# A change to a kernel

A Trainium2 kernel in raw Bass. Each change is traced through the code before it is run; then its result is given, and at the end why.

## The inputs

From the reference program:

~~~python
kernel_name = 'mk_hybrid_d1_jaxref_r8_fc5d6f'
~~~

The reference program's inputs, by name, type and shape:

~~~text
L0_attn_a_x: float32 [1, 2048, 128]
L0_attn_a_adaptive_scale: float32 [16]
L0_attn_a_Wq: float32 [1024, 128]
L0_attn_a_bq: float32 [1024]
L0_attn_a_Wk: float32 [1024, 128]
L0_attn_a_bk: float32 [1024]
L0_attn_a_Wv: float32 [1024, 128]
L0_attn_a_bv: float32 [1024]
L0_attn_a_Wo: float32 [128, 1024]
L0_attn_a_bo: float32 [128]
L0_attn_a_gamma: float32 [128]
L0_attn_a_beta: float32 [128]
L0_attn_b_w_aq: float32 [128, 8, 128]
L0_attn_b_w_ak: float32 [128, 8, 128]
L0_attn_b_w_av: float32 [128, 8, 128]
L0_attn_b_w_ao: float32 [8, 128, 128]
L0_ffn_W1: float32 [128, 512]
L0_ffn_b1: float32 [512]
L0_ffn_W2: float32 [512, 128]
L0_ffn_b2: float32 [128]
~~~

## The kernel

This version passes the check below. Parts that the changes do not touch are left out, as marked.

~~~python
from contextlib import ExitStack
import numpy as np
import concourse.bass as bass
from concourse import mybir
F32 = mybir.dt.float32
F32R = mybir.dt.float32r
F16 = mybir.dt.float16
I32 = mybir.dt.int32
ALU = mybir.AluOpType
ACT = mybir.ActivationFunctionType
X_AXIS = mybir.AxisListType.X
P = 128
T = 2048
D = 128
TILES = T // P
BLK = 512
BLOCKS = T // BLK
BT = BLK // P
EPS = 1e-5
HA, DA = 16, 64
SCALE_A = DA ** -0.5
ITER_A = HA // 2
UNITS_A = 2 * BLOCKS
STEPS_A = TILES // 2
G_A = UNITS_A * STEPS_A
# ... lines 26 to 33 stand in the diff
V1_AT = 2
V2_AT = V1_AT + DA
VCOL = V2_AT + DA
HB, DB = 8, 128
V1B_AT = 2
# ... lines 39 to 45 left out
SLOTS_B = 4
# ... lines 47 to 52 left out
ROW_UNIT = 2.0 ** 15
LIFT_B = float(np.log(2.0 ** 4))
OUT_A = 3 * HB
SCALES_B = 3 * HB + 1
def steps_b(qb):
    return BT * (qb + 1)
# ... lines 59 to 70 stand in the diff
        items += [("turned",)] if step == 3 else [("output",)] if step == 7 else []
    if not (last and hs == 1) and qb < 3 and step in HEAD_STEPS:
        part = HEAD_STEPS.index(step)
        items += [("project", 2 * qb + part)] if qb < 2 else [("values", part)]
    return items
# ... lines 76 to 83 left out
def plan_items_b():
    names = {"P": "project", "V": "values"}
    counts, items = {}, {}
    for qb, steps in enumerate(PLAN_B):
        for step, words in enumerate(steps):
# ... lines 89 to 105 left out
def ring_items_b(ul, step, first, last):
    hs, qb = divmod(ul, BLOCKS)
    items = []
    for item in ITEMS_OF_PLAN_B[qb, step]:
# ... lines 110 to 112 left out
        if item[0] in ("turned", "output") and first and ul == 0:
# ... lines 114 to 119 left out
    hs, qb = divmod(ul, BLOCKS)
    return (hs + (target < qb)) * BLOCKS + target
def count_items(items_of, units, steps_of, last=False):
    return sum(len(items_of(ul, s, False, last)) for ul in range(units) for s in range(steps_of(ul)))
# ... lines 124 to 126 left out
ROWS_LEAD = BLOCKS + 16
# ... lines 128 to 135 left out
def number_items_a():
    table, n = {}, LEAD_A
    for it in range(ITER_A):
        for ul in range(UNITS_A):
            for step in range(STEPS_A):
                items = ring_items_a(ul, step, it == 0, it == ITER_A - 1)
# ... lines 142 to 145 left out
ITEMS_A = number_items_a()
# ... lines 147 to 151 left out
PLACES_B = [(it, ul, step) for it in range(ITER_B) for ul in range(UNITS_B) for step in range(steps_b(ul % BLOCKS))]
def number_items_b():
    items_at, rows_of, values_of, n = {}, {0: ROWS_LEAD_B, 1: LEAD_B - 1}, {0: VALUES_AT[BLOCKS - 1]}, LEAD_B
    for g, (it, ul, step) in enumerate(PLACES_B):
        items_at[g] = []
        for item in ring_items_b(ul, step, it == 0, it == ITER_B - 1):
# ... lines 158 to 164 left out
ITEMS_B, ROWS_OF_B, VALUES_OF_B, END_B = number_items_b()
# ... lines 166 to 174 left out
    it, ul, step = PLACES_B[g - delay]
    return [(it * 2 + ul // BLOCKS, n, item[1]) for n, item in ITEMS_B[g - delay] if item[0] == "project"]
def build(nc, x, adaptive_scale, Wq, bq, Wk, bk, Wv, bv, Wo, bo, gamma, beta,
          w_aq, w_ak, w_av, w_ao, W1, b1, W2, b2, rope_cos, rope_sin, out):
    ctx = ExitStack()
    with ctx:
        def sb(name, shape, dt=F32):
            return ctx.enter_context(nc.sbuf_tensor(name, shape, dt))
        def pb(name, shape):
            return ctx.enter_context(nc.psum_tensor(name, shape, F32))
        def sem(name):
            return ctx.enter_context(nc.semaphore(name))
# ... lines 187 to 204 left out
        WOH = sb("WOH", [P, 8, D], F16)
        WOL = sb("WOL", [P, 8, D], F16)
# ... lines 207 to 210 left out
        HS = sb("HS", [P, BLOCKS, BLK], F16)
        LS = sb("LS", [P, BLOCKS, BLK], F16)
# ... lines 213 to 223 left out
        lifts = sb("lifts", [P, HA])
# ... lines 225 to 232 left out
        rowmask = sb("rowmask", [BT, BT, P])
# ... lines 234 to 253 left out
        vdown = sb("vdown", [P, 1])
        KH16, KL16, QH16, QL16 = ([sb(f"{name}16_{i}", [P, T], F16) for i in range(2)]
                                  for name in ("KH", "KL", "QH", "QL"))
        mask_ident = sb("mask_ident", [P, P], F16)
        later_keys = sb("later_keys", [P, P], F16)
# ... lines 259 to 264 stand in the diff
        braw = F[0:HA, 1, 0:P]
        sraw = F[:, 1, P:P + HA]
        WH, WL = (SHARED[:, i * HA * WCOL // 2:(i + 1) * HA * WCOL // 2].bitcast(F16).rearrange(
            "p (h c) -> p h c", c=WCOL) for i in range(2))
        QKB = SHARED[:, HA * WCOL:HA * WCOL + HA]
# ... lines 270 to 272 left out
        XH, XL = XNT[:, 0:T // 2].bitcast(F16), XNT[:, T // 2:T].bitcast(F16)
# ... lines 274 to 279 left out
        PA = PAB[:, 0:half_ab].bitcast(F16).rearrange("p (s q) -> p s q", s=SLOTS_A)
        PB = PAB[:, half_ab:2 * half_ab].bitcast(F16).rearrange("p (s q) -> p s q", s=SLOTS_A)
# ... lines 282 to 286 left out
        PAH = PBUF[:, 0:2 * BLK].bitcast(F16).rearrange("p (s q) -> p s q", s=SLOTS_B)
        PAL = PBUF[:, 2 * BLK:4 * BLK].bitcast(F16).rearrange("p (s q) -> p s q", s=SLOTS_B)
# ... lines 289 to 296 left out
        ST = [pb(f"ST{i}", [P, 2 * BLK]) for i in range(2)]
        RING = [pb(f"RING{i}", [P, BLK]) for i in range(2)]
        OO = pb("OO", [P, 2 * BLK])
        O = [OO[:, 0:BLK], OO[:, BLK:2 * BLK]]
        RING3 = [RING[0], RING[1], O[1]]
        QUARTER = [ST[i // 2][:, (i % 2) * BLK:(i % 2 + 1) * BLK] for i in range(4)]
        SB = [QUARTER[0], QUARTER[1]]
        OB = [(O[0], QUARTER[2]), (O[1], QUARTER[2])]
# ... lines 305 to 343 left out
        vscale_ready = sem("vscale_ready")
        wt_act = sem("wt_act")
        wt_dve = sem("wt_dve")
        ones_set = sem("ones_set")
# ... lines 348 to 353 stand in the diff
        wl_ready = sem("wl_ready")
        wv_high = sem("wv_high")
        wv_ready = sem("wv_ready")
        bv_ready = sem("bv_ready")
# ... lines 358 to 369 left out
        def phase(n):
            s = Phase()
            s.ring_put = sem(f"ring_put_{n}")
            s.ring_taken = sem(f"ring_taken_{n}")
# ... lines 374 to 377 left out
            s.scores = sem(f"scores_{n}")
            s.exps = sem(f"exps_{n}")
# ... lines 380 to 383 left out
        sa, sbb = phase("a"), phase("b")
        def wait(eng, s, value):
            if not isinstance(value, int) or value > 0:
                eng.wait_ge(s, value)
        def move_queries(eng, hs, blk):
            q = slice(blk * BLK, (blk + 1) * BLK)
            high, low = HS[:, blk, :], LS[:, blk, :]
            for dst, src in ((QL16[hs][0:DA, q], high[0:DA, :]), (QL16[hs][DA:P, q], low[0:DA, :]),
                             (QH16[hs][DA:P, q], high[0:DA, :])):
                eng.dma_start(dst, src).then_inc(parts_moved[blk], 16)
        def move_keys(eng, hs, blk, moved):
# ... lines 395 to 401 stand in the diff
        def _(sp):
            xin = x[0].rearrange("(t p) c -> p t c", p=P)
            for b in range(BLOCKS):
                sp.dma_start(X[:, b * BT:(b + 1) * BT, :], xin[:, b * BT:(b + 1) * BT, :]).then_inc(x_in[b], 16)
            sp.dma_start(wqk_raw[0:DA, :, :], Wq.rearrange("(h d) c -> d h c", d=DA)).then_inc(w_in, 16)
            sp.dma_start(wqk_raw[DA:P, :, :], Wk.rearrange("(h d) c -> d h c", d=DA)).then_inc(w_in, 16)
            sp.dma_start(braw[:, 0:DA], bq.rearrange("(h d) -> h d", d=DA)).then_inc(w_in, 16)
            sp.dma_start(braw[:, DA:P], bk.rearrange("(h d) -> h d", d=DA)).then_inc(w_in, 16)
            sp.dma_start(sraw, adaptive_scale.partition_broadcast(P)).then_inc(w_in, 16)
            sp.dma_start(wv_raw, Wv.rearrange("(j p) c -> p j c", p=P)).then_inc(vw_in, 16)
            sp.dma_start(wo_raw, Wo.rearrange("p (j c) -> p j c", c=P)).then_inc(vw_in, 16)
            sp.dma_start(bv_col[:, :], bv.rearrange("(j p) -> p j", p=P), allow_slow_non_contiguous=True
                         ).then_inc(vw_in, 16)
            for dst, src in ((bo_b, bo), (gamma_b, gamma), (beta_b, beta), (b2_b, b2)):
                sp.dma_start(dst[:, :], src.partition_broadcast(P)).then_inc(c_in, 16)
            sp.dma_start(b1c[:, :], b1.rearrange("(j p) -> p j", p=P), allow_slow_non_contiguous=True
                         ).then_inc(fw_in, 16)
            sp.dma_start(W1s[:, :], W1).then_inc(fw_in, 16)
            sp.dma_start(W2s[:, :, :], W2.rearrange("(j p) n -> p j n", p=P)).then_inc(fw_in, 16)
            wait(sp, wt_put, 8)
            sp.dma_start(WQKB[:, :, 0, :], w_aq).then_inc(bweights, 16)
            sp.dma_start(WQKB[:, :, 1, :], w_ak).then_inc(bweights, 16)
# ... lines 424 to 429 stand in the diff
            for blk in range(1, BLOCKS):
# ... lines 431 to 436 stand in the diff
                        wait(sp, sa.scores, head * BLOCKS * STEPS_A)
                        move_keys(sp, (head + 1) % 2, item[1], parts_moved)
                        move_queries(sp, (head + 1) % 2, item[1])
            wait(sp, sa.ring_taken, END_A)
            sp.dma_start(COS, rope_cos).then_inc(bweights, 16)
            sp.dma_start(SIN, rope_sin).then_inc(bweights, 16)
            sp.dma_start(WAO, w_ao.rearrange("h d m -> d h m")).then_inc(bweights, 16)
            oout = out[0].rearrange("(t p) c -> p t c", p=P)
            for b in range(BLOCKS):
                wait(sp, x_ready, BLOCKS + b + 1)
                sp.dma_start(oout[:, b * BT:(b + 1) * BT, :], X[:, b * BT:(b + 1) * BT, :]).then_inc(out_done, 16)
            wait(sp, out_done, 16 * BLOCKS)
        @block.gpsimd
        def _(pool):
            tick = [0]
            def link(ins):
                tick[0] += 1
                ins.then_inc(pchain, 1)
                pool.wait_ge(pchain, tick[0])
            link(pool.memset(ident[:, :], 0.0))
            pool.affine_select(out=ident[:, :], in_=ident[:, :], compare_op=ALU.not_equal, fill=1.0, base=0,
                               pattern=[[-1, P]], channel_multiplier=1).then_inc(consts, 1)
            link(pool.memset(mask_raw, 0.0))
            pool.affine_select(out=mask_raw[:, 0, :], in_=mask_raw[:, 0, :], compare_op=ALU.is_ge, fill=MASKED,
                               base=0, pattern=[[-1, P]], channel_multiplier=1)
            pool.affine_select(out=mask_raw[:, 1, :], in_=mask_raw[:, 1, :], compare_op=ALU.is_ge, fill=MASKED,
                               base=0, pattern=[[1, P]], channel_multiplier=-1).then_inc(consts, 1)
            link(pool.memset(rowmask[:, :, :], 0.0))
# ... lines 465 to 475 stand in the diff
                pool.wait_ge(wh_ready, i + 1)
                pool.tensor_tensor(WL[:, i * 4:i * 4 + 4, 0:P], w_scaled[:, i * 4:i * 4 + 4, :],
                                   WH[:, i * 4:i * 4 + 4, 0:P], ALU.subtract).then_inc(wl_ready, 1)
            pool.wait_ge(vw_in, 48)
            pool.wait_ge(vscale_ready, 2)
            pool.wait_ge(qk_summed, 2)
            pool.tensor_tensor(bv_wide, bv_col[:, :].unsqueeze(2).broadcast_to((P, 8, P)),
                               vup[:, 0:1].unsqueeze(2).broadcast_to((P, 8, P)), ALU.mult).then_inc(bv_ready, 1)
            def p_low(step, g):
                pool.wait_ge(sa.exps, g + 1)
                wait(pool, sa.pv, g - SLOTS_A + 1)
# ... lines 487 to 491 left out
            pool.tensor_tensor(XN[:, :, :], XN[:, :, :], bo_b[:, :].unsqueeze(1).broadcast_to((P, TILES, D)),
                               ALU.add).then_inc(xbo, 1)
            pool.tensor_tensor(X[:, :, :], X[:, :, :], beta_b[:, :].unsqueeze(1).broadcast_to((P, TILES, D)),
                               ALU.add).then_inc(xbo, 1)
# ... lines 496 to 498 left out
            def scale_weights_b(head):
# ... lines 500 to 503 left out
                at = 2 * HB + head
                pool.tensor_tensor(wb_tmp[:, head % 2, 2 * DB:3 * DB], WVB[:, head, :],
                                   b_up[:, at:at + 1].broadcast_to((P, DB)), ALU.mult).then_inc(wb_put, 1)
# ... lines 507 to 520 left out
            def add_b2(r, b):
                pool.wait_ge(xn_ready, (1 + 2 * r) * BLOCKS + b + 1)
                a = X[:, b * BT:(b + 1) * BT, :]
                pool.tensor_tensor(a, a, b2_b[:, :].unsqueeze(1).broadcast_to((P, BT, D)), ALU.add).then_inc(xb2, 1)
            half = DB // 2
            pool.wait_ge(wb_low, 1)
            for part, src in enumerate((WHB, WLB)):
                two = src[:, 0, 0:2 * DB].rearrange("p (a c) -> p a c", c=DB)
                pool.tensor_copy(swapped_b[:, part, :, 0:half], two[:, :, half:DB])
                pool.tensor_copy(swapped_b[:, part, :, half:DB], two[:, :, 0:half]).then_inc(swapped_ready, 1)
            for b in range(BLOCKS):
                add_b2(0, b)
            def rope_sum_b(j, item, f, swap):
                pool.wait_ge(sbb.ring_taken, item + 1)
                pool.tensor_tensor(f, f, swap, ALU.add).then_inc(sbb.rope_summed, 1)
            def low_b(hs, j, index, f):
                q = slice(j // 2 * BLK, (j // 2 + 1) * BLK)
                high, low = ((QH16, QL16), (KH16, KL16))[j % 2]
# ... lines 539 to 549 left out
            for g, (it, ul, step) in enumerate(PLACES_B):
                c0 = max(0, step - BT * (ul % BLOCKS)) * P
                pool.wait_ge(sbb.exps, g + 1)
                wait(pool, sbb.pv, g - SLOTS_B + 1)
# ... lines 554 to 567 left out
        def _(act):
# ... lines 569 to 723 left out
            for g, (it, ul, step) in enumerate(PLACES_B):
# ... lines 725 to 728 left out
                wait(act, p_low_ready_b, g - PR_SLOTS_B + 1)
                act.wait_ge(sbb.scores, g + 1)
                act.activation(PRB[g % PR_SLOTS_B][:, c0:BLK], SB[g % 2][:, c0:BLK], ACT.Exp, scale=scale)
                wait(act, sbb.pv, g - SLOTS_B + 1)
                act.activation(PAH[:, g % SLOTS_B, c0:BLK], SB[g % 2][:, c0:BLK], ACT.Exp, scale=scale
                               ).then_inc(sbb.exps, 1)
# ... lines 735 to 756 left out
        def _(dve):
            tick = [0]
            def link(ins):
                ins.then_inc(chain, 1)
                tick[0] += 1
                dve.wait_ge(chain, tick[0])
# ... lines 763 to 769 left out
            def normalise(n, b, src=X, signal=xn_ready):
                slot = n % SLOTS_LN
                dve.wait_ge(std_ready, n + 1)
                dve.reciprocal(rstd[:, slot, :], std[:, slot, :]).then_inc(rstd_ready, 1)
                dve.wait_ge(rstd_ready, n + 1)
                for i in range(BT):
                    ins = dve.tensor_scalar(XN[:, b * BT + i, :], src[:, b * BT + i, :], meanvar[:, slot, i, 0:1],
                                            rstd[:, slot, i:i + 1], ALU.subtract, ALU.mult)
# ... lines 778 to 783 stand in the diff
            ins.then_inc(zeros_set, 1)
            def scale_and_shift(n):
                slot = n % SLOTS_LN
                dve.wait_ge(std_ready, n + 1)
                dve.reciprocal(rstd[:, slot, :], std[:, slot, :]).then_inc(rstd_ready, 1)
                dve.wait_ge(rstd_ready, n + 1)
                dve.scalar_tensor_tensor(shift[:, slot, :], meanvar[:, slot, :, 0], -1.0, rstd[:, slot, :],
                                         ALU.mult, ALU.mult).then_inc(shift_ready, 1)
# ... lines 792 to 840 left out
            dve.tensor_reduce(vsum[:, :], PR[:, 0, :], X_AXIS, ALU.add).then_inc(vsum_ready, 1)
            def power_of_two():
# ... lines 843 to 846 left out
                dve.tensor_scalar(vup[:, :].bitcast(I32), vexp[:, :].bitcast(I32), -1.0, float(204 << 23),
                                  ALU.mult, ALU.add).then_inc(vscale_ready, 1)
                dve.tensor_scalar(vdown[:, :].bitcast(I32), vexp[:, :].bitcast(I32), 1.0, float(50 << 23),
                                  ALU.mult, ALU.add).then_inc(vscale_ready, 1)
            def low_block(count, b, bank):
                dve.wait_ge(xh_ready, count)
                q = slice(b * BLK, (b + 1) * BLK)
                dve.tensor_tensor(XL[:, q], bank[:, :], XH[:, q], ALU.subtract).then_inc(xnt_ready, 1)
            scale_heads()
            for i in range(4):
                dve.wait_ge(wt_put, i + 1)
                dve.tensor_tensor(w_scaled[:, i * 4:i * 4 + 4, :].rearrange("p h (a c) -> p h a c", c=DA),
                                  QUARTER[i].rearrange("p (h a c) -> p h a c", a=2, c=DA),
                                  qk_table[:, i * 4:i * 4 + 4, :].unsqueeze(3).broadcast_to((P, 4, 2, DA)),
                                  ALU.mult).then_inc(wt_dve, 1)
            power_of_two()
# ... lines 863 to 870 stand in the diff
                                         ALU.add, ALU.subtract).then_inc(sa.ring_taken, 1)
            def take_values_a(hs, half, bank, item):
                dve.wait_ge(sa.ring_put, item + 1)
                vp = VP[:, hs, half * 8:half * 8 + 8, :]
                vf = bank[:, :].rearrange("p (t c) -> p t c", c=DA)
                link(dve.tensor_copy(vp[:, :, V1_AT:V2_AT], vf))
                dve.tensor_tensor(vp[:, :, V2_AT:VCOL], vf, vp[:, :, V1_AT:V2_AT], ALU.subtract
                                  ).then_inc(sa.ring_taken, 1)
            def take_max(s, bank, item, qt, c, width, chunks, last, unit):
                dve.wait_ge(s.ring_put, item + 1)
                dve.reduce_max(maxes[:, qt, c:c + 1], bank[:, 0:width], X_AXIS).then_inc(s.ring_taken, 1)
                if last:
                    dve.wait_ge(s.ring_taken, item + 1)
                    dve.tensor_reduce(negmax[:, :], maxes[:, :, 0:chunks], X_AXIS, ALU.max, negate=True
                                      ).then_inc(s.max_ready, 1)
                    dve.wait_ge(s.max_ready, unit + 1)
            def take_max_a(bank, item, i, unit):
                dve.wait_ge(sa.ring_put, item + 1)
                dve.reduce_max(maxes[:, i // BLOCKS, i % BLOCKS:i % BLOCKS + 1], bank[:, :], X_AXIS
                               ).then_inc(sa.ring_taken, 1)
                if i == 15:
                    dve.wait_ge(sa.ring_taken, item + 1)
                    dve.tensor_reduce(negmax[:, :], maxes[:, :, :], X_AXIS, ALU.max, negate=True
                                      ).then_inc(sa.max_ready, 1)
                    dve.wait_ge(sa.max_ready, unit + 1)
            def take_rows(s, bank, item, dst, lift):
                dve.wait_ge(s.ring_put, item + 1)
# ... lines 898 to 903 stand in the diff
                dve.tensor_tensor(ATL[:, :], bank[:, :], ATH[:, :], ALU.subtract).then_inc(s.ring_taken, 1)
            def take_turned_b(bank, item, head):
                dve.wait_ge(sbb.ring_put, item + 1)
                at = 2 * HB + head
                dve.tensor_scalar(AT[:, :], bank[:, :], b_down[:, at:at + 1], None, ALU.mult
                                  ).then_inc(sbb.ring_taken, 1)
            def sum_squares_b(i):
                dve.wait_ge(b_squared, i + 1)
                src = PBUF[:, i * 8 * DB:(i + 1) * 8 * DB].rearrange("p (h c) -> p h c", c=DB)
                dve.tensor_reduce(b_sums[:, i * 8:(i + 1) * 8], src, X_AXIS, ALU.add).then_inc(b_summed, 1)
            def sum_squares_wo():
                dve.wait_ge(b_squared, 4)
                dve.tensor_reduce(b_sums[:, OUT_A:OUT_A + 1], wo_squares[:, :], X_AXIS, ALU.add).then_inc(b_summed, 1)
# ... lines 917 to 920 left out
            def bound_heads_b(bank, item):
                dve.wait_ge(sa.ring_put, item + 1)
                qk = 2 * HB
                dve.tensor_scalar(b_bound[:, 0:qk], bank[:, 0:qk], 4.0, 1e35, ALU.max, ALU.min)
                dve.tensor_scalar(b_bound[:, qk:SCALES_B], bank[:, qk:SCALES_B], 1e-30, 1e35, ALU.max, ALU.min
                                  ).then_inc(sa.ring_taken, 1)
                dve.wait_ge(sa.ring_taken, item + 1)
            def scale_heads_b(part):
# ... lines 929 to 941 left out
                else:
                    up = b_up[:, 0:2 * HB].rearrange("p (h a) -> p h a", a=2)
                    dve.scalar_tensor_tensor(lifts_b[:, :], up[:, :, 0], LIFT_B * DB, up[:, :, 1], ALU.mult,
                                             ALU.mult).then_inc(b_scaled, 1)
            def take_output_a(bank, item, qb):
                dve.wait_ge(sa.ring_put, item + 1)
                a = XN[:, qb * BT:(qb + 1) * BT, :].rearrange("p a c -> p (a c)")
                dve.scalar_tensor_tensor(a, bank[:, :], b_down[:, OUT_A:OUT_A + 1], a, ALU.mult, ALU.add
                                         ).then_inc(sa.ring_taken, 1)
            def take_output(s, bank, item, acc, qb):
                dve.wait_ge(s.ring_put, item + 1)
                a = acc[:, qb * BT:(qb + 1) * BT, :]
                dve.tensor_tensor(a, a, bank[:, :].rearrange("p (a c) -> p a c", c=D),
                                  ALU.add).then_inc(s.ring_taken, 1)
            def normalise_a(ul, units_done):
                hs, qb = divmod(ul, BLOCKS)
                dve.wait_ge(sa.pv, units_done * STEPS_A)
# ... lines 959 to 970 left out
            for i in range(2):
                dve.wait_ge(wv_high, i + 1)
                dve.scalar_tensor_tensor(WL[:, i * 8:(i + 1) * 8, WV_AT:WCOL],
                                         QUARTER[i].rearrange("p (a c) -> p a c", c=DA), vup[:, 0:1],
                                         WH[:, i * 8:(i + 1) * 8, WV_AT:WCOL], ALU.mult, ALU.subtract
                                         ).then_inc(wv_ready, 1)
            dve.wait_ge(consts, 4)
            for c in range(BLOCKS):
                for qt in range(BT):
                    n = BLOCKS + c * BT + qt
                    take_max_a(RING3[n % 3], n, qt * BLOCKS + c, 0)
                if c == 1:
# ... lines 983 to 989 stand in the diff
                for i in (2 * half, 2 * half + 1):
                    n = MAX_LEAD[i]
                    take_max_a(RING3[n % 3], n, i, 1)
            dve.wait_ge(xbo, 2)
            for g in range(ITER_A * G_A):
                u, step = divmod(g, STEPS_A)
                head, qb = divmod(u, BLOCKS)
                if step == LAG_A and u:
                    normalise_a((u - 1) % UNITS_A, u)
# ... lines 999 to 1008 left out
                for n, item in ITEMS_A[g]:
                    bank = RING3[n % 3]
                    if item[0] == "total":
                        bound_heads_b(bank, n)
# ... lines 1013 to 1021 stand in the diff
                        take_values_a((head + 1) % 2, item[1], bank, n)
                    elif item[0] == "turned":
                        take_turned(sa, bank, n)
                    else:
                        take_output_a(bank, n, (qb - 1) % BLOCKS)
            def settle(*places):
                for i in places:
# ... lines 1029 to 1033 left out
                    else:
                        dve.wait_ge(sa.ring_taken, END_A if b == 3 else END_A - 2)
# ... lines 1036 to 1061 left out
            def take_projected_b(j, bank, item, index):
                dve.wait_ge(sbb.ring_put, item + 1)
                wait(dve, sbb.operands_ready, index - 1)
                s, r = j % 2, bank
                q = slice(j // 2 * BLK, (j // 2 + 1) * BLK)
                half = DB // 2
                dve.tensor_tensor(F[:, s, :], r[:, :], COS[:, q], ALU.mult)
                dve.tensor_tensor(SWAP[0:half, s, :], r[half:P, :], SIN[0:half, q], ALU.mult)
                dve.tensor_tensor(SWAP[half:P, s, :], r[0:half, :], SIN[half:P, q], ALU.mult
                                  ).then_inc(sbb.ring_taken, 1)
# ... lines 1072 to 1082 left out
            def take_values_b(hs, part, bank, item, count):
                dve.wait_ge(vb_high, count)
                v = VBS[:, hs, part * BT:(part + 1) * BT, :]
                dve.tensor_tensor(v[:, :, V2B_AT:VB], bank[:, :].rearrange("p (t c) -> p t c", c=DB),
                                  v[:, :, V1B_AT:V2B_AT], ALU.subtract).then_inc(sbb.ring_taken, 1)
# ... lines 1088 to 1093 left out
            def take_block_b(b):
                for i in range(2):
                    j, item = 2 * b + i, PROJECT_AT[b] + 2 * i
                    q = slice(b * BLK, (b + 1) * BLK)
                    dve.wait_ge(sbb.ring_put, item + 1)
                    wait(dve, sbb.operands_ready, j - 3)
                    dve.tensor_tensor(F_LEAD[j % 4], RING3B[item % 3][:, :], COS[:, q], ALU.mult
                                      ).then_inc(sbb.ring_taken, 1)
# ... lines 1102 to 1138 left out
            for g, (it, ul, step) in enumerate(PLACES_B):
                hs, qb = divmod(ul, BLOCKS)
                head = it * 2 + hs
                place = g - (len(PLACES_B) - TILES)
# ... lines 1143 to 1172 left out
            dve.wait_ge(sbb.ring_taken, n)
# ... lines 1174 to 1178 left out
            dve.wait_ge(sbb.ring_taken, n + 2)
# ... lines 1180 to 1184 left out
        def _(pe):
# ... lines 1186 to 1192 left out
            for i in range(8):
# ... lines 1194 to 1210 left out
                at = (i if i < 4 else i % 2) * 4
# ... lines 1212 to 1214 left out
            def claim(s, item):
                wait(pe, s.ring_taken, item - 2)
            def claim_a(item):
                wait(pe, sa.ring_taken, item - RINGS_A + 1)
            def project_a(blk, item, head):
# ... lines 1220 to 1225 left out
                pe.matmul(bank[:, :], WH[:, head, 0:P], XL[:, q], start=False, stop=True).then_inc(sa.ring_put, 1)
            def values_a(half, item, head):
# ... lines 1228 to 1230 left out
                for t in range(8):
                    m = slice((half * 8 + t) * P, (half * 8 + t + 1) * P)
                    bank = RING3[item % 3][:, t * DA:(t + 1) * DA]
                    pe.matmul(bank, XH[:, m], wh, start=True, stop=False)
                    pe.matmul(bank, XH[:, m], wl, start=False, stop=False)
                    ins = pe.matmul(bank, XL[:, m], wh, start=False, stop=True)
                ins.then_inc(sa.ring_put, 1)
            def max_a(unit, i, item):
# ... lines 1239 to 1245 stand in the diff
                pe.matmul(RING3[item % 3][:, :], QL16[head % 2][:, at:at + P], KH16[head % 2][:, c * BLK:(c + 1) * BLK],
                          start=True, stop=True).then_inc(sa.ring_put, 1)
            def rows_a(item, unit):
                claim_a(item)
                pe.wait_ge(sa.max_ready, unit + 1)
                pe.transpose(RING3[item % 3][0:BT, 0:P], negmax[:, :], ident[:, :]).then_inc(sa.ring_put, 1)
            def total_b(item):
                claim_a(item)
                pe.wait_ge(b_summed, 4)
                pe.matmul(RING3[item % 3][:, 0:SCALES_B], ones_f[:, :], b_sums[:, :], start=True, stop=True
                          ).then_inc(sa.ring_put, 1)
            def rows(s, bank, item, unit):
                claim(s, item)
                pe.wait_ge(s.max_ready, unit + 1)
                pe.transpose(bank[0:BT, 0:P], negmax[:, :], ident[:, :]).then_inc(s.ring_put, 1)
            def turned(s, bank, item, src, units_done):
# ... lines 1262 to 1266 left out
                ins.then_inc(s.ring_put, 1)
            def output(s, bank, item, w, turned_item):
                claim(s, item)
                pe.wait_ge(s.ring_taken, turned_item + 1)
                for i in range(BT):
                    ins = pe.matmul(bank[:, i * D:(i + 1) * D], AT[:, i * P:(i + 1) * P], w, start=True, stop=True)
                ins.then_inc(s.ring_put, 1)
            pe.wait_ge(vscale_ready, 2)
            for blk in range(2):
                pe.wait_ge(xnt_ready, blk + 1)
                project_a(blk, blk, 0)
                pe.wait_ge(xn_ready, 2 + blk + 1)
                turn_block(2 + blk, 2 + blk, O[blk])
            pe.wait_ge(xnt_ready, BLOCKS)
            for blk in range(2, BLOCKS):
                project_a(blk, blk, 0)
# ... lines 1283 to 1289 stand in the diff
                    max_a(0, qt * BLOCKS + c, BLOCKS + c * BT + qt)
                if c == 1:
                    pe.wait_ge(wt_act, 2)
                    pe.wait_ge(bv_ready, 1)
                    for j in range(8):
# ... lines 1295 to 1297 left out
            rows_a(ROWS_LEAD, 0)
# ... lines 1299 to 1301 left out
            def pv_a(g, j):
# ... lines 1303 to 1307 left out
                if m == 0:
                    wait(pe, a2_ready, u)
                for qt in range(BT):
                    at = j * BLK + qt * P
                    high, low = PA[:, step % SLOTS_A, at:at + P], PB[:, step % SLOTS_A, at:at + P]
# ... lines 1313 to 1320 left out
            def output_a(item, turned_item, pair):
                claim_a(item)
                pe.wait_ge(sa.ring_taken, turned_item + 1)
                pe.wait_ge(wo_low, 1)
                high, low = WOH[:, pair, :], WOL[:, pair, :]
# ... lines 1326 to 1330 left out
                ins.then_inc(sa.ring_put, 1)
            def turned_a(item, qb, units_done):
# ... lines 1333 to 1336 left out
                ins.then_inc(sa.ring_put, 1)
            def scores_a(g):
                u, step = divmod(g, STEPS_A)
                head, qb = divmod(u, BLOCKS)
                hs = head % 2
                q = slice(qb * BLK, (qb + 1) * BLK)
                wait(pe, sa.exps, g - 1)
                for j in range(2):
                    keys = slice((2 * step + j) * P, (2 * step + j + 1) * P)
                    tile = ST[step % 2][:, j * BLK:(j + 1) * BLK]
# ... lines 1347 to 1352 stand in the diff
                head, qb = divmod(u, BLOCKS)
                if item[0] == "total":
                    total_b(n)
                elif item[0] == "max":
                    max_a(u + item[1], item[2], n)
                elif item[0] == "rows":
                    rows_a(n, u + 1)
                    rows_item = n
                elif item[0] == "project":
                    project_a(item[1], n, head + 1)
                elif item[0] == "values":
                    values_a(item[1], n, head + 1)
                elif item[0] == "turned":
                    turned_a(n, (qb - 1) % BLOCKS, u)
                    turned_item = n
                else:
                    output_a(n, turned_item, (u - 1) // UNITS_A)
            for g in range(ITER_A * G_A):
                u, step = divmod(g, STEPS_A)
# ... lines 1372 to 1378 stand in the diff
                    for half in range(2):
# ... lines 1380 to 1388 stand in the diff
                        pe.wait_ge(sa.ring_taken, last_values_item(head) + 1)
                    pv_a(g - LAG_A, 0)
                    for n, item in items[before:before + 1]:
                        ring_item_a(n, item, u)
                    pv_a(g - LAG_A, 1)
                    before += 1
                for n, item in items[before:]:
                    ring_item_a(n, item, u)
            for g in range(ITER_A * G_A - LAG_A, ITER_A * G_A):
# ... lines 1398 to 1401 left out
            pe.wait_ge(sa.ring_taken, END_A)
            def hidden_part(r, b, j):
                wait(pe, hid_ready, (r * BLOCKS + b - 1) * CH + j + 1)
# ... lines 1405 to 1410 left out
            def turn_x(n):
                pe.wait_ge(xn_ready, n + 1)
                wait(pe, xnt_ready, n)
                turn_block(n, n % BLOCKS, O[0])
            def ffn_out(r, b):
                wait(pe, x_ready, r * BLOCKS + b)
# ... lines 1417 to 1433 left out
            def project_b(j, bank, item, head):
# ... lines 1435 to 1440 left out
                pe.matmul(bank[:, :], WHB[:, head, w], XL[:, q], start=False, stop=True).then_inc(sbb.ring_put, 1)
            def values_b(part, bank, item, head):
# ... lines 1443 to 1451 left out
                ins.then_inc(sbb.ring_put, 1)
            def max_b(hs, qb, i, c, bank, item, head):
# ... lines 1454 to 1457 left out
                at = qb * BLK + i * P
                if c == qb:
                    pe.matmul(bank[:, i * P:(i + 1) * P], mask_ident[:, :], later_keys[:, :], start=True, stop=True)
                pe.matmul(bank[:, 0:width], QH16[hs][:, at:at + P], KH16[hs][:, c * BLK:c * BLK + width],
                          start=(c < qb), stop=True, skip_group_check=True).then_inc(sbb.ring_put, 1)
# ... lines 1463 to 1465 left out
            def project_lead(b):
                pe.wait_ge(xnt_ready, 2 * BLOCKS + b + 1)
                q = slice(b * BLK, (b + 1) * BLK)
                for i in range(2):
# ... lines 1470 to 1473 left out
                    high, low = swapped_b[:, 0, i, :], swapped_b[:, 1, i, :]
# ... lines 1475 to 1520 left out
            def pv_b(g, half):
# ... lines 1522 to 1529 left out
                for qt in range(max(2 * half, step - BT * qb), 2 * half + 2):
                    if step == 0 and qt == 3:
                        wait(pe, sbb.fourth_taken, it * UNITS_B + ul)
                    bank, at = (OB[ul % 2][0], qt * V2B_AT) if qt < 3 else (OB[ul % 2][1], 0)
                    o = bank[:, at:at + V2B_AT]
                    tile = slice(qt * P, (qt + 1) * P)
                    high, low = PAH[:, g % SLOTS_B, tile], PAL[:, g % SLOTS_B, tile]
# ... lines 1537 to 1573 left out
            for g, (it, ul, step) in enumerate(PLACES_B):
# ... lines 1575 to 1583 left out
                items = ITEMS_B[g]
# ... lines 1585 to 1618 left out
def rope_tables():
    half = DB // 2
# ... lines 1621 to 1642 left out
~~~

## The check

Each version is built for the chip and then run in the instruction-level simulator with its race detector on. The run must end, and the outputs must be finite and agree with the reference within bounds. A version can fail by a data race, a semaphore race, a deadlock, NaN or inf, wrong values, a read of memory that it has not written, or a refusal by the build. The simulator fills memory that was never written with NaN and refuses most reads of bytes that still belong to an earlier tile.

## Change 1, to the kernel above

~~~diff
--- before.py
+++ after.py
@@ -26,8 +26,9 @@
 SLOTS_A = 4
 LAG_A = 3
 PR_SLOTS = 3
-HEAD_STEPS = (0, 4)
-MOVES = 6
+HEAD_STEPS = (1, 5)
+QUERY_MOVES, KEY_MOVES = 3, 4
+MOVES = QUERY_MOVES + KEY_MOVES
 RINGS_A = 3
 WV_AT = 2 * DA
 WCOL = WV_AT + DA
@@ -59,12 +60,12 @@
 G_B = 2 * sum(steps_b(q) for q in range(BLOCKS))
 def ring_items_a(ul, step, first, last):
     hs, qb = divmod(ul, BLOCKS)
-    ahead, at = (1, 2 * step + 4) if step < 6 else (2, 2 * step - 12)
+    ahead, at = (1, 2 * step + 4) if step < 6 else (2, 0)
     items = []
     if first and (ul, step) == (3, 3):
         items += [("total",)]
-    if not (last and ul + ahead >= UNITS_A):
-        items += [("max", ahead, at), ("max", ahead, at + 1)]
+    if step % 2 == 0 and not (last and ul + ahead >= UNITS_A):
+        items += [("max", ahead, at + i) for i in range(4)]
     if step == 6 and not (last and ul + 1 == UNITS_A):
         items += [("rows", 1)]
     if ((ul - 1) % UNITS_A) // BLOCKS == 1 and not (first and ul == 0):
@@ -259,6 +260,7 @@
         later_keys_t = sb("later_keys_t", [P, P], F16)
         row_units = sb("row_units", [P, P], F16)
         MROW = sb("MROW", [P, 2, BLK], F16)
+        QX = sb("QX", [P, 2, BLK], F16)
         wqk_raw = RAW[:, 0:HA * P].rearrange("p (h c) -> p h c", c=P)
         wv_raw = RAW[:, HA * P:HA * P + HA * DA].rearrange("p (j c) -> p j c", c=P)
         wo_raw = RAW[:, HA * P + HA * DA:HA * P + 2 * HA * DA].rearrange("p (j c) -> p j c", c=P)
@@ -348,6 +350,7 @@
         zeros_set = sem("zeros_set")
         parts_moved = [sem(f"parts_moved{i}") for i in range(BLOCKS)]
         keys_lead = [sem(f"keys_lead{i}") for i in range(BLOCKS)]
+        qx_moved = sem("qx_moved")
         p_low_ready = sem("p_low_ready")
         xh_ready = sem("xh_ready")
         wh_ready = sem("wh_ready")
@@ -395,7 +398,8 @@
             q = slice(blk * BLK, (blk + 1) * BLK)
             high, low = HS[:, blk, :], LS[:, blk, :]
             for dst, src in ((KH16[hs][0:DA, q], high[DA:P, :]), (KH16[hs][DA:P, q], high[DA:P, :]),
-                             (KL16[hs][DA:P, q], low[DA:P, :])):
+                             (KL16[hs][DA:P, q], low[DA:P, :]),
+                             (KL16[hs][0:DA, q.start + P:q.start + 2 * P], low[DA:P, P:2 * P])):
                 eng.dma_start(dst, src).then_inc(moved[blk], 16)
         block = ctx.enter_context(nc.Block())
         @block.sync
@@ -424,6 +428,7 @@
             sp.dma_start(WVB, w_av).then_inc(bweights, 16)
             sp.wait_ge(sa.ring_taken, 1)
             move_queries(sp, 0, 0)
+            sp.dma_start(QX[0:DA, 0, :], LS[0:DA, 0, :]).then_inc(qx_moved, 16)
             for blk in range(2, BLOCKS):
                 sp.wait_ge(sa.ring_taken, blk + 1)
                 move_keys(sp, 0, blk, keys_lead)
@@ -431,6 +436,12 @@
                 move_queries(sp, 0, blk)
             for g in range(ITER_A * G_A):
                 head = g // STEPS_A // BLOCKS
+                if g % STEPS_A == 0 and g + STEPS_A < ITER_A * G_A:
+                    nhead, nqb = divmod(g // STEPS_A + 1, BLOCKS)
+                    wait(sp, sa.scores, g + 1)
+                    sp.wait_ge(parts_moved[nqb], (nhead * MOVES + QUERY_MOVES) * 16)
+                    sp.dma_start(QX[0:DA, (nqb) % 2, :], QL16[nhead % 2][DA:P, nqb * BLK:(nqb + 1) * BLK]
+                                 ).then_inc(qx_moved, 16)
                 for n, item in ITEMS_A[g]:
                     if item[0] == "project":
                         sp.wait_ge(sa.ring_taken, n + 1)
@@ -465,11 +476,11 @@
             pool.affine_select(out=rowmask[:, :, :], in_=rowmask[:, :, :], compare_op=ALU.not_equal,
                                fill=1.0 / ROW_UNIT, base=0, pattern=[[-1, BT], [0, P]], channel_multiplier=1).then_inc(consts, 1)
             pool.memset(MROW[:, :, :], 0.0)
-            link(pool.memset(row_units[:, :], 0.0))
-            pool.memset(row_units[0:BT, :], ROW_UNIT)
             pool.wait_ge(zeros_set, 1)
             for i in range(2):
-                ins = pool.memset(KL16[i][0:BT, :], ROW_UNIT)
+                units = KL16[i][0:BT, :].rearrange("p (b t c) -> p b t c", t=BT, c=P)
+                pool.memset(units[:, :, 0, :], ROW_UNIT)
+                ins = pool.memset(units[:, :, 2:BT, :], ROW_UNIT)
             ins.then_inc(consts, 1)
             pool.memset(VP[:, :, :, 0:V1_AT], 1.0).then_inc(ones_set, 1)
             for i in range(4):
@@ -778,6 +789,10 @@
                 ins.then_inc(signal, 1)
             dve.memset(eps[:, :], EPS)
             dve.memset(ones_f[:, :], 1.0).then_inc(const_r, 1)
+            link(dve.memset(row_units[:, :], 0.0))
+            for at in (0, DA):
+                dve.memset(row_units[at:at + BT, :], ROW_UNIT)
+            dve.memset(QX[DA:P, :, :], 0.0)
             for i in range(2):
                 dve.memset(KL16[i][0:DA, :], 0.0)
                 ins = dve.memset(QH16[i][0:DA, :], 0.0)
@@ -863,8 +878,8 @@
             def take_projected_a(head, blk, bank, item):
                 dve.wait_ge(sa.ring_put, item + 1)
                 if head > 0:
-                    dve.wait_ge(keys_lead[blk], 3 * 16)
-                    dve.wait_ge(parts_moved[blk], (head * MOVES - 3) * 16)
+                    dve.wait_ge(keys_lead[blk], KEY_MOVES * 16)
+                    dve.wait_ge(parts_moved[blk], (head * MOVES - KEY_MOVES) * 16)
                 bias = QKB[:, head:head + 1]
                 link(dve.tensor_scalar(HS[:, blk, :], bank[:, :], bias, None, ALU.add))
                 dve.scalar_tensor_tensor(LS[:, blk, :], bank[:, :], bias, HS[:, blk, :],
@@ -898,6 +913,14 @@
                 rows = bank[0:BT, 0:P].unsqueeze(1).broadcast_to((BT, BT, P))
                 dve.scalar_tensor_tensor(dst.rearrange("p (a c) -> p a c", c=P), rows, lift, rowmask[:, :, :],
                                          ALU.add, ALU.mult).then_inc(s.ring_taken, 1)
+            def take_rows_a(bank, item, unit):
+                head, qb = divmod(unit, BLOCKS)
+                dve.wait_ge(sa.ring_put, item + 1)
+                rows = bank[0:BT, 0:P].unsqueeze(1).broadcast_to((BT, BT, P))
+                for dst in (QH16[head % 2][0:BT, qb * BLK:(qb + 1) * BLK], QX[DA:DA + BT, unit % 2, :]):
+                    ins = dve.scalar_tensor_tensor(dst.rearrange("p (a c) -> p a c", c=P), rows,
+                                                   lifts[0:BT, head:head + 1], rowmask[:, :, :], ALU.add, ALU.mult)
+                ins.then_inc(sa.ring_taken, 1)
             def take_turned(s, bank, item):
                 dve.wait_ge(s.ring_put, item + 1)
                 link(dve.tensor_copy(ATH[:, :], bank[:, :]))
@@ -983,7 +1006,7 @@
                     dve.wait_ge(c_in, 64)
                     dve.wait_ge(bo_put, 1)
                     dve.tensor_tensor(bo_b[:, :], bo_b[:, :], QUARTER[2][:, 0:D], ALU.add).then_inc(bo_ready, 1)
-            take_rows(sa, RING3[ROWS_LEAD % 3], ROWS_LEAD, QH16[0][0:BT, 0:BLK], lifts[0:BT, 0:1])
+            take_rows_a(RING3[ROWS_LEAD % 3], ROWS_LEAD, 0)
             for half in range(2):
                 n = VALUES_LEAD[half]
                 take_values_a(0, half, RING3[n % 3], n)
@@ -1013,9 +1036,7 @@
                     elif item[0] == "max":
                         take_max_a(bank, n, item[2], u + item[1])
                     elif item[0] == "rows":
-                        nhead, nqb = divmod(u + 1, BLOCKS)
-                        take_rows(sa, bank, n, QH16[nhead % 2][0:BT, nqb * BLK:(nqb + 1) * BLK],
-                                  lifts[0:BT, nhead:nhead + 1])
+                        take_rows_a(bank, n, u + 1)
                     elif item[0] == "project":
                         take_projected_a(head + 1, item[1], bank, n)
                     elif item[0] == "values":
@@ -1239,7 +1260,7 @@
                 head, qb = divmod(unit, BLOCKS)
                 if i == 0 and (head > 0 and qb == 0 or unit == 1):
                     for moved in parts_moved:
-                        pe.wait_ge(moved, (head * MOVES + 3) * 16)
+                        pe.wait_ge(moved, (head * MOVES + QUERY_MOVES) * 16)
                 claim_a(item)
                 qt, c = divmod(i, BLOCKS)
                 at = qb * BLK + qt * P
@@ -1283,7 +1304,7 @@
             pe.wait_ge(consts, 4)
             pe.wait_ge(zeros_set, 1)
             for c in range(BLOCKS):
-                pe.wait_ge(keys_lead[c], 3 * 16)
+                pe.wait_ge(keys_lead[c], KEY_MOVES * 16)
                 if c == 0:
                     pe.wait_ge(parts_moved[0], 3 * 16)
                 for qt in range(BT):
@@ -1347,6 +1368,47 @@
                     pe.matmul(tile, KH16[hs][:, keys], QL16[hs][:, q], start=True, stop=False)
                     ins = pe.matmul(tile, KL16[hs][:, keys], QH16[hs][:, q], start=False, stop=True)
                 ins.then_inc(sa.scores, 1)
+            def scores_in_halves_a(g, maxima):
+                u, step = divmod(g, STEPS_A)
+                head, qb = divmod(u, BLOCKS)
+                hs = head % 2
+                q = slice(qb * BLK, (qb + 1) * BLK)
+                lower, upper = slice(0, DA), slice(DA, P)
+                keys0, keys1 = (slice((2 * step + j) * P, (2 * step + j + 1) * P) for j in range(2))
+                tile0, tile1 = (ST[step % 2][:, j * BLK:(j + 1) * BLK] for j in range(2))
+                kh0, kl0, kh1, kl1 = (KH16[hs][upper, keys0], KL16[hs][upper, keys0],
+                                      KH16[hs][lower, keys1], KL16[hs][lower, keys1])
+                qh0, ql0, rows0 = QH16[hs][upper, q], QL16[hs][upper, q], QX[upper, u % 2, :]
+                qh1, ql1, rows1 = QL16[hs][lower, q], QX[lower, u % 2, :], QH16[hs][lower, q]
+                def maximum(place, queries, half):
+                    if not maxima:
+                        return
+                    item, (_, ahead, i) = maxima[place]
+                    mhead, mqb = divmod(u + ahead, BLOCKS)
+                    if i == 0 and mqb == 0:
+                        for moved in parts_moved:
+                            pe.wait_ge(moved, (mhead * MOVES + QUERY_MOVES) * 16)
+                    qt, c = divmod(i, BLOCKS)
+                    at = mqb * BLK + qt * P
+                    claim_a(item)
+                    pe.matmul(RING3[item % 3][:, :], queries[mhead % 2][half, at:at + P],
+                              KH16[mhead % 2][half, c * BLK:(c + 1) * BLK], start=True, stop=True
+                              ).then_inc(sa.ring_put, 1)
+                if step == 0:
+                    pe.wait_ge(qx_moved, (u + 1) * 16)
+                maximum(0, QL16, lower)
+                maximum(1, QH16, upper)
+                wait(pe, sa.exps, g - 1)
+                pe.matmul(tile0, kh0, qh0, start=True, stop=False)
+                pe.matmul(tile1, kh1, qh1, start=True, stop=False)
+                pe.matmul(tile0, kl0, qh0, start=False, stop=False)
+                pe.matmul(tile1, kl1, qh1, start=False, stop=False)
+                pe.matmul(tile0, kh0, ql0, start=False, stop=False)
+                maximum(2, QL16, lower)
+                pe.matmul(tile0, row_units[upper, :], rows0, start=False, stop=True)
+                pe.matmul(tile1, row_units[lower, :], rows1, start=False, stop=False)
+                pe.matmul(tile1, kh1, ql1, start=False, stop=True).then_inc(sa.scores, 1)
+                maximum(3, QH16, upper)
             rows_item, turned_item = ROWS_LEAD, None
             def ring_item_a(n, item, u):
                 nonlocal rows_item, turned_item
@@ -1372,7 +1434,12 @@
                 head, qb = divmod(u, BLOCKS)
                 if step == 0:
                     pe.wait_ge(sa.ring_taken, rows_item + 1)
-                if g != 1:
+                items = ITEMS_A[g]
+                beside = []
+                if step % 2 == 0:
+                    beside = [] if g == 0 else [(n, item) for n, item in items if item[0] == "max"]
+                    scores_in_halves_a(g, beside)
+                elif g != 1:
                     scores_a(g)
                 if g == 0:
                     scores_a(1)
@@ -1380,9 +1447,8 @@
                         values_a(half, VALUES_LEAD[half], 0)
                         for i in (2 * half, 2 * half + 1):
                             max_a(1, i, MAX_LEAD[i])
-                items = ITEMS_A[g]
                 before = sum(item[0] == "max" for n, item in items)
-                for n, item in items[:before]:
+                for n, item in items[len(beside):before]:
                     ring_item_a(n, item, u)
                 if g >= LAG_A:
                     if step == LAG_A and qb == 0:
~~~

### Trace

1. The hunks in order.
   - Constants: HEAD_STEPS becomes (1, 5); MOVES becomes 3 + 4 = 7.
   - `ring_items_a`: four "max" items on each even step instead of two on every step.
   - New SBUF tensor QX [P, 2, BLK] F16, 2048 bytes per partition; new semaphore `qx_moved`.
   - `move_keys`: a fourth DMA into KL16[hs][0:64], second 128-column tile of the block.
   - SP: a lead copy LS → QX slot 0, then one QX copy per unit.
   - Pool: the row_units memset goes away; KL16[0:4] units go only to tiles 0, 2, 3 of each block.
   - DVE: memsets of row_units (0:4 and 64:68) and QX[64:128]; wait values in `take_projected_a`; `take_rows_a` with two destinations.
   - PE: wait values; `scores_in_halves_a` on even steps with maxima inside; item slicing in the main loop.

2. Max schedule. Steps 0, 2, 4 give i = 4..7, 8..11, 12..15 for u+1. Step 6 gives 0..3 for u+2. The lead supplies 0..3 of unit 1 through MAX_LEAD. Each unit still gets 16. i == 15 falls in step 4 and "rows" in step 6, so negmax exists and is next rewritten a unit later. `maxes` for u+2 is written after `dve.wait_ge(sa.max_ready, unit + 1)`. Closed.

3. Algebra of an even step. keys0 is tile 2·step = 0, 4, 8, 12; keys1 is 1, 5, 9, 13, always second in its block, which is the tile the fourth DMA fills. From `move_queries`: QL16 lower = high q, QL16 upper = low q, QH16 upper = high q.
   - Tile0 (upper): kh·qh + kl·qh + kh·ql + row_units[64:128]·QX[64:128].
   - Tile1 (lower): kh·(QL16 lower = high q), kl·same, row_units[0:64]·QH16 lower (rows 0:4, zeros elsewhere), kh·(QX lower = low q).
   - Both match `scores_a`'s sum. Odd steps use tiles 2 and 3 of a block, whose KL16 lower part keeps units in 0:4 and zeros elsewhere.

4. Do the units survive? The rearrange with t=4 writes index 0 and 2:4. Tile 1 is zeroed by DVE, then filled by DMA. That DMA follows `ring_taken`, which follows the DVE memset on the same queue. Pool writes disjoint columns after `pool.wait_ge(zeros_set, 1)`. `consts` still totals 4: ident, mask, rowmask, KL16.

5. row_units and QX initial bytes. The `link` orders the full memset before the two partial ones; these and QX[64:128] precede the `zeros_set` increment on DVE, and PE has `pe.wait_ge(zeros_set, 1)`. 2^15 fits fp16. Phase B's use of row_units is left out; MROW starts as all zeros and the second unit rows can only meet whatever is in its partitions 64:68. No printed line writes there.

6. Move counts. parts_moved[blk] after head 0: 3·16. After head h: (3 + 7h)·16. PE waits (head·7 + 3)·16, equal. DVE before overwriting HS/LS for head h waits (7h − 4)·16 = (3 + 7(h−1))·16, and keys_lead 4·16, covering the fourth read. PE's lead wait on keys_lead is also 64.

7. Does the lead QX copy race with DVE overwriting LS[:, 0, :] for head 1? DVE has no wait on qx_moved. However PE at g=0 has `pe.wait_ge(qx_moved, (u + 1) * 16)`, and the project item is at step 1, later on PE; DVE waits for its ring_put. Ordered transitively.

8. QX per unit. At g = 8u SP waits scores ≥ 8u+1, then fills slot (u+1)%2 (BLOCKS is even, so nqb%2 agrees). The slot's last readers are unit u−1's scores, all counted by 8u. The increment sits on the last tile1 matmul; the Trainium skill's TensorE page says MATMULs complete in program order, so tile0's reads are done.
   - qx_moved: u=0 → 16, u=1 → 32. The copy for u+1 is issued only after PE passed its wait for u, so one is in flight at a time. Last: g = 504 has g + 8 = 512, not below 512, so none is issued.
   - Source: QL16 upper, guarded by parts_moved[nqb]. For nqb=3 at qb=2, SP has already issued the next head's moves of block 3 (qb=1, step 5). Can their increments stand in? Those moves followed ring_taken, which followed DVE's wait for the full older count, so the old DMAs had landed. They target the other buffer. Closed.
   - Later overwrite of QL16[nhead%2] waits scores ≥ head·32, past PE's qx wait.

9. `take_rows_a`. QX[64:68, unit%2] and QH16[0:4] are written at step 6 of the preceding unit. PE issued rows after all scores of the slot's former unit, and PE at step 0 waits ring_taken ≥ rows_item+1. The increment is on the second write; DVE is strict FIFO. Inputs (PSUM rows, rowmask, lifts) all start at partition 0, so no SBUF inputs start in different quadrants; output at 64 is a legal start. Both copies round identically, so even and odd steps keep one shift.

10. Row tiles and banks. The PSUM page warns that different row tiles must not write one bank at the same time. Tile0's five writes are all upper, into ST[0:512]; tile1's five are not mixed: four in all, each lower, into ST[512:1024] (tile0 also has four: kh·qh, kl·qh, kh·ql, rows). The counts just named correct the "five". Each maximum is one matmul into its own ring bank, freed by `claim_a`. ST is reused after `wait(pe, sa.exps, g - 1)`. Lhs and rhs start at the same partition in every call: 0/0 or 64/64. Groups start and stop once per bank.

11. Deadlock through maxima inside scores? With first item a, places 0, 1, 2 need ring_taken ≥ a−2, a−1, a: only items of earlier steps. Place 3 needs a+1 but comes after the scores increment. So even a DVE wait on exps of this g in the omitted lines would be met. SP: PE at qb=2 step 6 needs parts_moved, issued by SP at qb=1 step 5; SP's g=8u wait needs only PE's scores g. No cycle.

12. Item slicing. "total" is in step 3, without maxima: before = 0, and it goes between the pv halves. Even steps: beside = 4, before = 4, `items[4:4]` is empty, and rows or others follow. g=0: beside empty, so all four go through `ring_item_a`, after lead items 0..3 of unit 1. At g=0 the scores read query block 0 and key block 0, both awaited in the lead. Last units: maxima empty returns early.

13. Values of the maximum: only high·high now. Softmax is invariant to the shift; dropping low parts moves it by about 2^-11 of the products, within fp16 range of the exponentials unless scores are huge. MAX and rows remain finite.

14. Project at steps 1, 5: head+1 goes to the other buffers; last project at qb=1 step 5 and values at qb=2 steps 1, 5, before qb=2 step 6 or next head's pv. `last_values_item` is left out; it guards that read at LAG_A.

15. Weighing. No fault is found in printed lines. The riskiest new access is tile1's read of QX lower, closed by `pe.wait_ge(qx_moved, (u + 1) * 16)` with SP's wait on scores before reuse. Residual doubts are 2 KiB more SBUF, whose total cannot be formed, and omitted lines. The forecast is a pass.

Verdict before the run: it passes the check (chance of passing: 82 in 100).

### Result

The version passed the check. It also gave the right result on a Trainium2 chip.

## Why change 1 passed

A near version failed with a semaphore race:

~~~text
SemaphoreRace: SP (I-119) increments semaphore 153:qx_moved from 32 to 48 and is not ordered after PE (I-14158)'s wait for it >= 32, which can be met by SP (I-100) (incremented it to 32) and also by this update: on hardware the wait may pass after either.
~~~

From that version to this one:

~~~diff
--- before.py
+++ after.py
@@ -439,5 +439,5 @@
                 if g % STEPS_A == 0 and g + STEPS_A < ITER_A * G_A:
                     nhead, nqb = divmod(g // STEPS_A + 1, BLOCKS)
-                    wait(sp, sa.scores, g)
+                    wait(sp, sa.scores, g + 1)
                     sp.wait_ge(parts_moved[nqb], (nhead * MOVES + QUERY_MOVES) * 16)
                     sp.dma_start(QX[0:DA, (nqb) % 2, :], QL16[nhead % 2][DA:P, nqb * BLK:(nqb + 1) * BLK]
~~~

The fragile point is the single counter `qx_moved`, shared by every QX copy. PE waits `pe.wait_ge(qx_moved, (u + 1) * 16)` at step 0 of unit u, and SP's copy for unit u+1 raises the counter to (u+2)·16. That copy's increment must be ordered after PE's wait, or after the increments that the wait counts.

The passing line is `wait(sp, sa.scores, g + 1)` with g = 8u. Score number 8u+1 is incremented by the last tile1 matmul of step 0, which PE issues after the wait. So SP's next increment is ordered behind it.

The near version waited for `g`. Score 8u comes from step 7 of unit u−1, before PE's wait for unit u. For u = 1, SP at g = 8 needed only 8 scores and could raise the counter from 32 to 48 while PE still waited for 32, exactly the values in the message. Slot reuse was already safe with `g`, since unit u−1's reads are counted by 8u. The extra 1 protects the semaphore's count, not the slot's reuse.

The rule comes from the message. The Trainium skill's DMA page gives the chip-side reason: with two DMAs in flight on one semaphore, early engine increments of the later one can fill the count before the earlier one has landed. The near version on a chip: not run.

The trace in hindsight. The forecast was right. Step 8 decided it: SP waits for scores ≥ 8u+1, and "The copy for u+1 is issued only after PE passed its wait for u". It tied this to the last tile1 matmul. Its closing list in step 15 names the same pair.

Step 10 is false in "Tile0's five writes" and "tile1's five": each tile has four matmuls, as the same step then corrects. Step 13's "only high·high now" is too broad: the maxima that still go through `max_a`, all of unit 0's and the first eight of unit 1's, multiply all 128 partitions of QL16 and KH16 and so keep the product of low q and high k.

Steps 5 and 14 lean on omitted lines: phase B's use of row_units and `last_values_item`. The pass settles these doubts for this kernel in the simulator, along with the unsummed SBUF space. The correct chip result supports the values there.

To carry over. When successive DMAs share one counting semaphore and the consumer waits for each one's count in turn, check that each is issued only after the consumer has passed its wait for the previous one, or after the previous one's increments have arrived; a wait that merely frees the destination slot can be one count too early.
